# A change to a kernel

A Trainium2 kernel in raw Bass. Each change is traced through the code before it is run; then its result is given, and at the end why.

## The inputs

The reference program's inputs, by name, type and shape:

~~~text
x: float32 [32, 128, 128]
ctx_1024: float32 [32, 77, 128]
mask_Bx1xSxS2_ff1: float32 [32, 1, 128, 77]
L0_attn_Wq: float32 [128, 128]
L0_attn_Wk: float32 [128, 128]
L0_attn_Wv: float32 [128, 128]
L0_attn_Wo: float32 [128, 128]
L0_attn_gn_weight: float32 [128]
L0_attn_gn_bias: float32 [128]
L0_xattn_wq_w: float32 [128, 128]
L0_xattn_wq_b: float32 [128]
L0_xattn_wk_w: float32 [128, 128]
L0_xattn_wk_b: float32 [128]
L0_xattn_wv_w: float32 [128, 128]
L0_xattn_wv_b: float32 [128]
L0_xattn_wo_w: float32 [128, 128]
L0_xattn_wo_b: float32 [128]
L0_ffn_ln1_g: float32 [128]
L0_ffn_ln1_b: float32 [128]
L0_ffn_attn_w: float32 [128, 128]
L0_ffn_ln2_g: float32 [128]
L0_ffn_ln2_b: float32 [128]
L0_ffn_gate_w: float32 [8, 128]
L0_ffn_gate_proj: float32 [8, 512, 128]
L0_ffn_up_proj: float32 [8, 512, 128]
L0_ffn_down_proj: float32 [8, 128, 512]
L1_attn_W_write: float32 [128, 128]
L1_attn_W_read: float32 [128, 128]
L1_attn_decay: float32 []
L1_attn_log_alpha: float32 []
L1_xattn_Wq: float32 [128, 128]
L1_xattn_Wk: float32 [128, 128]
L1_xattn_Wv: float32 [128, 128]
L1_xattn_Wp: float32 [128, 128]
L1_xattn_bp: float32 [128]
L1_xattn_lq1: float32 [4]
L1_xattn_lk1: float32 [4]
L1_xattn_lq2: float32 [4]
L1_xattn_lk2: float32 [4]
L1_xattn_subln_w: float32 [8]
L1_ffn_Wg: float32 [8, 128]
L1_ffn_W1: float32 [8, 256, 128]
L1_ffn_W2: float32 [8, 128, 256]
L1_ffn_W3: float32 [8, 256, 128]
~~~

## The kernel

This version passes the check below. Parts that the changes do not touch are left out, as marked.

~~~python
import math
from collections import namedtuple
from contextlib import ExitStack
import concourse.bass as bass
import numpy as np
from concourse import mybir
F32 = mybir.dt.float32
F16 = mybir.dt.float16
BF16 = mybir.dt.bfloat16
I32 = mybir.dt.int32
ALU = mybir.AluOpType
ACT = mybir.ActivationFunctionType
AX = mybir.AxisListType
P = 128
EPS = 1e-5
def build(nc, D, out):
    NB, S, C = D["x_tok"].shape[1], D["x_T"].shape[2], D["x_T"].shape[0]
    SK = D["ctx_T"].shape[2]
    GB = 4
    NG = NB // GB
    GN = GB * S
    NE0, I0 = D["gate_T"].shape[1], D["gate_T"].shape[2]
    NE1, I1 = D["w1_T"].shape[1], D["w1_T"].shape[2]
    CAP = NB * S // NE1
    NEG = 1e9
    with ExitStack() as ctx:
        def sb(name, shape, dt=F32, scope=ctx):
            return scope.enter_context(nc.sbuf_tensor(name, shape, dt))
        def signal(name):
            return ctx.enter_context(nc.semaphore(name))
        ps = ctx.enter_context(nc.psum_tensor("ps", [P, 8, 512], F32))
        x_tok = sb("x_tok_sb", [P, NB, C])
        x_Tp = sb("x_T_sb", [P, NB * S + 8])
        x_T = x_Tp[:, 8:].rearrange("p (b t) -> p b t", b=NB)
        ctx_T = sb("ctx_T_sb", [P, NB, SK])
        proj = sb("proj_sb", [P, D["proj"].shape[1], P])
        cols = sb("cols_sb", [P, D["cols"].shape[1]])
        rows = sb("rows_sb", [P, 2, P])
# ... lines 39 to 44 stand in the diff
        mv = sb("mv", [P, NB, 2])
        veps = sb("veps", [P, NB])
        rstd = sb("rstd", [P, NB])
        minus_half = sb("minus_half", [P, P])
        expert_w = sb("expert_w", [P, 3 * max(NE0 * I0, NE1 * I1)])
        filler = sb("filler", [P, 512], F16)
        gate_pad = sb("gate_pad_sb", [P, D["gate_pad"].shape[1]])
# ... lines 52 to 54 left out
        ident, headavg, diffs, causal, below, ones, mean8, same, before16 = [mats[:, i, :] for i in range(9)]
        iotas = picks[:, 14:14 + P]
        tokens = picks[:, 14 + P:14 + P + NB // 2]
        expert_of = picks[:, 30 + P:38 + P]
        powers = picks[:, 38 + P:38 + P + 27]
        less = picks[:, 65 + P:73 + P]
# ... lines 61 to 70 left out
        def W(n):
            return proj[:, PJ[n], :]
        def col(n):
            return cols[:, CO[n]:CO[n] + 1]
# ... lines 75 to 80 left out
        def signals(stage, names):
            return namedtuple(stage, names)(*[signal(f"{stage}_{n}") for n in names.split()])
# ... lines 83 to 85 left out
            kind = namedtuple(stage, names)
            return kind(*(*old, *fresh)[:len(names)]), kind(*(*stood, *[0] * len(names))[:len(names)])
        class Link:
            def __init__(self, e, done, before=0):
                self.e, self.done, self.n = e, done, before
            def __call__(self, ins):
                ins.then_inc(self.done, 1)
# ... lines 93 to 99 stand in the diff
        normed = signal("x_normalized")
        LN_AT = {"ret": 0, "x0": NG, "moe": 2 * NG, "fin": 4 * NG, "mem": 5 * NG, "x1": 6 * NG, "choice": 7 * NG}
        NORMED = {"ret": 0, "x0": NG, "fin": 2 * NG, "mem": 3 * NG, "x1": 4 * NG, "choice": 5 * NG}
        xT_full, xT_free = signal("x_T_turned"), signal("x_T_renewed")
        RENEWED = {"ret": 0, "fin": NG, "mem": 2 * NG}
        def keep_busy(e, bank, times):
            for _ in range(times):
                e.matmul(ps[:, bank, :], filler[:, 0:P], filler[:, :], start=True, stop=True)
        def layer_stats(e, at, G, src):
# ... lines 109 to 111 left out
            e.wait_ge(N.stats, at + 1)
# ... lines 113 to 115 left out
        def layer_rstd(e, at, G):
            e.wait_ge(N.aggr, at + 1)
            e.tensor_scalar(veps[:, group(G)], mv[:, group(G), 1], EPS, None, ALU.add).then_inc(N.eps, 1)
            e.wait_ge(N.eps, at + 1)
            e.tensor_tensor(rstd[:, group(G)], veps[:, group(G)], minus_half[:, 0:GB], ALU.pow).then_inc(N.rstd, 1)
        def normalize(e, at, G, src, dst):
            e.wait_ge(N.rstd, at + 1)
# ... lines 123 to 132 left out
        def add_to_x(e, G, summand, times=1.0):
# ... lines 134 to 137 left out
        def loads_sync(e):
            e.dma_start(proj[:, :, :], D["proj"]).then_inc(L.proj, 16)
            e.dma_start(x_T[:, 0:16, :], D["x_T"][:, 0:16, :]).then_inc(L.x_T0, 16)
            e.dma_start(x_T[:, 16:32, :], D["x_T"][:, 16:32, :]).then_inc(L.x_T1, 16)
            e.dma_start(picks[:, :], D["picks"]).then_inc(L.picks, 16)
            e.dma_start(cols[:, :], D["cols"]).then_inc(L.cols, 16)
            e.dma_start(mats[:, :, :], D["mats"]).then_inc(L.mats, 16)
            e.dma_start(decay_T[:, :, :], D["decay"]).then_inc(L.decay, 16)
# ... lines 146 to 151 stand in the diff
            e.dma_start(lams[:, :, :], D["lams"]).then_inc(L.later, 16)
            e.dma_start(gate_f.rearrange("p (e i) -> p e i", e=NE0), D["gate_T"]).then_inc(L.moe0, 16)
            e.dma_start(up_f.rearrange("p (e i) -> p e i", e=NE0), D["up_T"]).then_inc(L.moe0, 16)
            e.dma_start(down_f.rearrange("p (e k c) -> p e k c", e=NE0, c=C), D["down_T"]).then_inc(L.moe0, 16)
        R = signals("ret", "full7 free7 scored masked av y_copied ystat yaggr moments step root affine "
                    "out added")
# ... lines 158 to 167 left out
        def setup_gpsimd(e):
            e.memset(filler[:, :], 1.0).then_inc(setup, 1)
            e.wait_ge(L.picks, 16)
# ... lines 171 to 174 left out
        def ret_tensor(e):
            def project(G, which):
                n = 3 * G + which
                bank = 6 + n % 2
                if n >= 2:
                    e.wait_ge(R.free7, n - 1)
# ... lines 181 to 189 left out
                ins.then_inc(R.full7, 1)
            def scores(b):
# ... lines 192 to 195 left out
                e.wait_ge(R.free7, 3 * G + 2)
# ... lines 197 to 200 left out
                ins.then_inc(R.scored, 1)
            def values(b):
                G, i = divmod(b, GB)
                e.wait_ge(R.masked, 2 * b + 2)
                e.wait_ge(R.free7, 3 * G + 3)
# ... lines 206 to 225 left out
            e.wait_ge(L.mats, 16)
# ... lines 227 to 245 left out
        def ret_vector(e):
# ... lines 247 to 251 left out
            e.wait_ge(L.decay, 16)
            for b in range(NB):
                e.wait_ge(R.scored, b + 1)
# ... lines 255 to 291 left out
        def ret_scalar(e):
            def project(G, which):
# ... lines 294 to 296 left out
                e.wait_ge(R.full7, n + 1)
# ... lines 298 to 310 left out
                ins.then_inc(R.free7, 1)
            def affine(G):
                for b in range(G * GB, (G + 1) * GB):
                    ins = e.activation(yT[:, b, :], yT[:, b, :], ACT.Identity, scale=y_scale[:, b:b + 1],
                                       bias=y_bias[:, b:b + 1])
                ins.then_inc(R.affine, 1)
            e.wait_ge(L.picks, 16)
# ... lines 318 to 321 left out
            for b in range(NB + 1):
                G, i = divmod(b, GB)
                if i == 0 and G >= 1:
                    e.wait_ge(R.av, b)
                    e.copy(yT[:, group(G - 1), :], bank4(4 + (G - 1) % 2)).then_inc(R.y_copied, 1)
# ... lines 327 to 332 left out
            for G in range(NG + 2):
                if G + 1 < NG:
                    affine(G + 1)
                if G >= 2:
                    g = G - 2
                    e.wait_ge(xT_full, RENEWED["ret"] + g + 1)
                    e.copy(x_T[:, group(g), :], bank4(4 + g % 2)).then_inc(xT_free, 1)
        def ret_gpsimd(e):
            e.wait_ge(setup, HALF)
            for G in range(NG):
                layer_rstd(e, LN_AT["ret"] + G, G)
# ... lines 344 to 350 stand in the diff
        WIN, STEP = 27, 25
        c_qT = sb("x0_qT", [P, 2, GN], scope=x0_scope)
        c_kB = sb("x0_kB", [P, 2, 4, GB, SK], scope=x0_scope)
        c_V = sb("x0_V", [P, 2, 3, GB, C], scope=x0_scope)
        c_rep = sb("x0_ctx", [P, 2, GB, 3, P], scope=x0_scope)
        c_t = sb("x0_t", [P, 2, 8 * SK], scope=x0_scope)
# ... lines 357 to 365 stand in the diff
        qbias = sb("x0_qbias", [P, 1], scope=x0_scope)
        kbias = sb("x0_kbias", [P, 4], scope=x0_scope)
        x0_scope.close()
        Q_FACTOR = 1.0 / (NEG * math.sqrt(8.0))
        NU = 2 * NB
# ... lines 371 to 386 stand in the diff
                if n:
                    e.wait_ge(X.free7, n)
                if what == "q":
                    ins = e.matmul(ps[:, 7, :], W("x0_q"), x_T[:, group(G), :], start=True, stop=True)
                elif what == "k":
                    ins = e.matmul(ps[:, 7, 0:GB * SK], W("x0_k"), ctx_T[:, group(G), :], start=True, stop=True)
                elif what in ("V0", "V1", "V2"):
                    if what == "V0":
                        e.wait_ge(x0_in[G % 2], 16 * (G // 2 + 1))
                    for i in range(GB):
                        ins = e.matmul(ps[:, 7, i * C:(i + 1) * C], c_rep[:, G % 2, i, int(what[1]), :], W("x0_v"),
                                       start=True, stop=True)
                elif what == "out":
# ... lines 400 to 405 stand in the diff
                    ins = turn(e, 7, x_tile(G))
                ins.then_inc(X.full7, 1)
            def scores(u):
                b, half = divmod(u, 2)
                G, i = divmod(b, GB)
                if u >= 2:
                    e.wait_ge(X.sc_free, u - 1)
                if half == 0 and i == 0:
                    e.wait_ge(X.free7, USE7["k", G] + 1)
                for g in (2 * half, 2 * half + 1):
# ... lines 416 to 418 left out
                ins.then_inc(X.scored, 1)
            def turn_shifted(u):
                e.wait_ge(X.soft, u + 1)
                if u:
                    e.wait_ge(X.exped, u)
                for n in range(2):
                    for T in range(3):
                        ins = e.transpose(ps[:, 4 + n, T * S:(T + 1) * S],
                                          c_d[:, u % 2, T, 4 * n:4 * n + 4, :].rearrange("p j k -> p (j k)"), ident)
                ins.then_inc(X.turned, 1)
            def values(b):
                G, i = divmod(b, GB)
# ... lines 431 to 448 stand in the diff
            scores(0)
            scores(1)
# ... lines 451 to 468 stand in the diff
            def masked(u):
                b, half = divmod(u, 2)
                e.wait_ge(X.scored, u + 1)
                e.tensor_tensor(c_t[:, u % 2, :].rearrange("p (g j k) -> p g j k", g=2, j=4),
                                ps[:, 2 * half:2 * half + 2, 0:4 * SK].rearrange("p g (j k) -> p g j k", j=4),
                                c_mask[:, b:b + 1, :].unsqueeze(1).broadcast_to([P, 2, 4, SK]),
                                ALU.mult).then_inc(X.sc_free, 1)
            def negative(u):
                e.wait_ge(X.sc_free, u + 1)
                if u >= 3:
                    e.wait_ge(X.soft, u - 2)
                e.scalar_tensor_tensor(c_r[:, u % 3, :], c_t[:, u % 2, :], 0.0, c_t[:, u % 2, :], ALU.is_equal,
                                       ALU.subtract).then_inc(X.negated, 1)
            def lowest(u):
                e.wait_ge(X.negated, u + 1)
                if u >= 2:
# ... lines 485 to 501 stand in the diff
                e.wait_ge(X.full7, n)
                add_to_x(e, G, bank4(7)).then_inc(X.free7, 1)
                e.wait_ge(X.free7, n)
# ... lines 505 to 510 stand in the diff
                m = b // 2 - 1
                paired = b % 2 == 1 and 0 <= m < NB // 2
                if b == GB:
                    e.wait_ge(L.mask, 32)
                if b < NB:
                    masked(2 * b)
                if 0 <= 2 * b - 1 < NU:
                    lowest(2 * b - 1)
                if paired:
# ... lines 520 to 531 stand in the diff
            def job7(what, G):
                if what == "out":
                    return
                s = G % 2
                e.wait_ge(X.full7, USE7[what, G] + 1)
                if what == "q":
                    if G == 0:
                        e.wait_ge(X.init, 2)
                    if G >= 2:
                        e.wait_ge(X.scored, 2 * GB * (G - 1))
                    ins = e.activation(c_qT[:, s, :], ps[:, 7, :], ACT.Identity, scale=Q_FACTOR, bias=qbias[:, 0:1])
                elif what == "k":
                    if G >= 2:
                        e.wait_ge(X.scored, 2 * GB * (G - 1))
                    for j in range(4):
                        ins = e.activation(c_kB[:, s, j, :, :], ps[:, 7, 0:GB * SK].rearrange("p (b k) -> p b k", b=GB),
                                           ACT.Identity, scale=picks[:, 2 + j:3 + j], bias=kbias[:, j:j + 1])
                elif what in ("V0", "V1", "V2"):
                    if G == 0:
                        e.wait_ge(X.zeroed, 2)
                    if G >= 2:
                        e.wait_ge(X.val_full, GB * (G - 1))
                    for j in range(4):
                        rows_j = slice(32 * j, 32 * j + 32)
# ... lines 556 to 579 stand in the diff
                    b = G * GB + i
                    ins = e.activation(x_tok[:, b, :], x_tok[:, b, :], ACT.Identity, scale=rstd[:, b:b + 1],
                                       bias=c_shift[:, b:b + 1])
                ins.then_inc(normed, 1)
            for what in ("q", "k", "V0", "V1", "V2"):
# ... lines 585 to 595 stand in the diff
                    exponentials(2 * b)
                if i == 3 and 0 <= G - 1 < NG:
                    normalized(G - 1)
                if second:
                    job7(*second)
        def x0_gpsimd(e):
            def windows(u):
# ... lines 603 to 605 left out
            def shifted(u):
                e.wait_ge(X.peak, u + 1)
                if u >= 2:
                    e.wait_ge(X.turned, u - 1)
                e.tensor_tensor(c_d[:, u % 2, :, :, 0:WIN], windows(u),
                                c_m[:, u % 2, :].unsqueeze(1).unsqueeze(3).broadcast_to([P, 3, 8, WIN]),
                                ALU.subtract).then_inc(X.soft, 1)
            def norm_shift(G):
                at = LN_AT["x0"] + G
                layer_rstd(e, at, G)
                e.tensor_scalar(c_shift[:, group(G)], mv[:, group(G), 0], -1.0, None, ALU.mult).then_inc(X.shift, 1)
                e.wait_ge(N.rstd, at + 1)
                e.wait_ge(X.shift, 2 * G + 1)
                e.tensor_tensor(c_shift[:, group(G)], c_shift[:, group(G)], rstd[:, group(G)],
                                ALU.mult).then_inc(X.shift, 1)
            e.memset(c_d[:, :, :, :, :], 0.0).then_inc(X.zeroed, 1)
            e.memset(c_V[:, :, :, :, :], 0.0).then_inc(X.zeroed, 1)
            e.wait_ge(L.later, LATER)
            e.wait_ge(X.zeroed, 1)
            for b in range(X_LAST):
                G, i = divmod(b, GB)
# ... lines 627 to 634 stand in the diff
                    norm_shift(G - 1)
        def x0_sync(e):
            e.dma_start(c_mask[:, 0:GB, :], D["mask"][:, 0:GB, :]).then_inc(L.mask, 16)
            for G in range(2):
                e.dma_start(c_rep[:, G, :, :, :], D["ctx_win"][:, group(G), :, :]).then_inc(x0_in[G], 16)
            e.wait_ge(L.mask, 16)
            e.dma_start(c_mask[:, GB:, :], D["mask"][:, GB:, :]).then_inc(L.mask, 16)
            for G in range(NG - 2):
                e.wait_ge(X.full7, USE7["V2", G] + 1)
                e.dma_start(c_rep[:, G % 2, :, :, :], D["ctx_win"][:, group(G + 2), :, :]).then_inc(x0_in[G % 2], 16)
        def x0_left(e):
            e.wait_ge(X.free7, len(USE7))
        A_NAMES = ("nat_full nat_free split tr_full exped val_full sums_in val_free full2 free2 full3 free3 mT_full mT_free "
                   "keys z squares rms cN biased init lam rows_out sums_out")
# ... lines 649 to 680 left out
        def heads_of(table, att):
            first = table[:, 256 * att:256 * att + 256].rearrange("p (t j k) -> p j t k", t=2, j=4)
            return first, table[:, 512 + 52 * att:564 + 52 * att].rearrange("p (j k) -> p j k", j=4)
        QUERY_BANKS = (0, 1, 7)
        def misc_of(w):
            G, i = divmod(w, GB)
            jobs = ((("q", G + 1), ("V4", G)), (("V0", G + 1), ("renew", G - 2)),
                    (("rms", G - 1), ("V1", G + 1)), (("out", G - 1), ("k", G + 2)))[i]
            made = ("q", "k", "V0", "V1", "V4")
# ... lines 690 to 710 left out
        def x1_tensor(e):
            def misc(w, what, g):
                bank = bank_of(what, g)
                e.wait_ge(emptied(what, g), empties(what, g))
                if 0 <= w < NB:
                    e.wait_ge(A.exped, AB.exped + 4 * w + 3)
# ... lines 717 to 742 left out
            def by_query(b, s, n, part):
# ... lines 744 to 746 left out
                first, rest = heads_of(a_kB[32 * g:32 * g + 32, G % 2, i, :], att)
                q_g = a_qT[32 * g:32 * g + 32, G % 2, i * S:(i + 1) * S]
                to = ps[:, QUERY_BANKS[u % 3], 0:4 * SK].rearrange("p (j k) -> p j k", j=4)
# ... lines 750 to 753 left out
                else:
                    e.matmul(to[:, :, 64:SK], q_g, rest, start=True, stop=True).then_inc(A.nat_full, 1)
            def by_key(b, s, at):
# ... lines 757 to 762 left out
                if at == 0:
                    if n >= 2:
                        e.wait_ge(A.exped, AB.exped + n - 1)
# ... lines 766 to 769 left out
                T = tiles[at]
# ... lines 771 to 789 left out
            def values(b, att, summing):
                G, i = divmod(b, GB)
                if att == 0 and summing == 0:
                    e.wait_ge(A.exped, AB.exped + 4 * b + 4)
                    for what in ("V0", "V1", "V4"):
                        e.wait_ge(emptied(what, G), empties(what, G) + 1)
                    if b:
                        e.wait_ge(A.val_free, AB.val_free + b)
                terms = ((2 * att, 0, 0), (2 * att + 1, 1, 0), (4, 2 + att, 1 + att))
                dest = slice((2 * att + summing) * S, (2 * att + summing + 1) * S)
                for T, v, m in terms:
                    rows_T = slice(0, T_ROWS[T])
                    for g in range(4):
                        ch = slice(32 * g, 32 * g + 32)
# ... lines 804 to 806 left out
                if att == 1 and summing == 1:
                    ins.then_inc(A.val_full, 1)
            def turn_peaks(b):
                if b:
                    e.wait_ge(A.exped, AB.exped + 4 * b)
# ... lines 812 to 818 left out
            e.wait_ge(A.init, AB.init + 3)
# ... lines 820 to 841 left out
        def x1_vector(e):
# ... lines 843 to 851 left out
            def values_of(what, G):
                src = bank4(bank_of(what, G))
                e.wait_ge(filled(what, G), fills(what, G) + 1)
                if G >= 2:
                    e.wait_ge(A.val_full, AB.val_full + GB * (G - 1))
# ... lines 857 to 864 left out
            def products(b):
# ... lines 866 to 869 left out
                e.scalar_tensor_tensor(a_t[:, b % 2, 1, :], ps[:, 6, 2 * S:3 * S], neg_lam[:, 0:1], a_L[:, b % 2, 0, :],
                                       ALU.mult, ALU.mult).then_inc(A.val_free, 1)
# ... lines 872 to 881 left out
            def add_up(G):
                e.wait_ge(A.biased, AB.biased + G + 1)
# ... lines 884 to 888 left out
            e.wait_ge(L.later, LATER)
            e.wait_ge(A.init, AB.init + 3)
# ... lines 891 to 919 left out
        def x1_scalar(e):
            def misc(what, G):
# ... lines 922 to 935 left out
                elif what == "k":
                    if G:
                        e.wait_ge(A.keys, AB.keys + G)
                    e.copy(a_kT[:, :, :], src[:, 0:GB * SK].rearrange("p (b k) -> p b k", b=GB)).then_inc(
                        emptied(what, G), 1)
                else:
                    e.copy(x_T[:, group(G), :], bank4(bank_of(what, G))).then_inc(emptied(what, G), 1)
            def exponentials(b, s):
# ... lines 944 to 946 left out
                if b >= 2:
                    e.wait_ge(A.val_full, AB.val_full + b - 1)
                T = 0 if s < 2 else 2
# ... lines 950 to 955 left out
                ins.then_inc(A.exped, 1)
# ... lines 957 to 963 left out
            def sums(b):
                e.wait_ge(A.val_full, AB.val_full + b + 1)
                if b >= 2:
                    e.wait_ge(A.val_free, AB.val_free + b - 1)
                    e.wait_ge(A.z, AB.z + 2 * (b - 1))
                e.copy(a_L[:, b % 2, :, :], ps[:, 6, :].rearrange("p (a t q) -> p a t q", a=2, t=2)[:, :, 1, :]).then_inc(
                    A.sums_in, 1)
            def peaks_in(b):
# ... lines 972 to 974 left out
                e.copy(a_mT[:, b % 2, :], ps[:, 4, 0:S]).then_inc(A.mT_free, 1)
            misc("q", 0)
            misc("k", 0)
            e.wait_ge(A.init, AB.init + 7)
            e.activation(lw[:, 10:12], lw[:, 8:10], ACT.Exp).then_inc(A.lam, 1)
            for w in range(-1, A_LAST):
# ... lines 981 to 984 left out
                jobs = [job for job in misc_of(w) if job]
# ... lines 986 to 997 left out
        def x1_gpsimd(e):
            def spread_keys(G, js):
# ... lines 1000 to 1002 left out
                for j in js:
                    a, h = divmod(j, 4)
                    c1 = 512 + 13 * j
                    to = a_kB[:, G % 2, :, 256 * a:256 * a + 256].rearrange("p b (t j k) -> p b t j k", t=2, j=4)
# ... lines 1007 to 1026 left out
            def combine(b):
                G, i = divmod(b, GB)
                q = slice(i * S, (i + 1) * S)
                e.wait_ge(A.val_free, AB.val_free + b + 1)
# ... lines 1031 to 1035 left out
            e.memset(a_part[:, :, :, :], 0.0).then_inc(A.init, 1)
            e.tensor_copy(ident16[:, :], ident).then_inc(A.init, 1)
# ... lines 1038 to 1042 left out
            e.tensor_copy(a_less[:, 512:616].rearrange("p (j k) -> p j k", j=8),
                          less.unsqueeze(2).broadcast_to([P, 8, 13])).then_inc(A.init, 1)
            e.wait_ge(A.init, AB.init + 1)
            e.wait_ge(L.later, LATER)
            spread_keys(0, range(8))
            for w in range(-1, A_LAST):
# ... lines 1049 to 1053 left out
                if i == 0 and 0 <= G - 1 < NG:
                    e.tensor_tensor(x_tok[:, group(G - 1), :], x_tok[:, group(G - 1), :],
                                    rows[:, 1:2, :].broadcast_to([P, GB, C]), ALU.add).then_inc(A.biased, 1)
# ... lines 1057 to 1060 left out
        def x1_sync(e):
            for G in range(2):
                e.dma_start(ctx_r[:, G, :, :], D["ctx_rep"][:, group(G), :]).then_inc(ctx_in[G], 16)
            for G in range(NG):
                if G + 2 < NG:
                    e.wait_ge(filled("V4", G), fills("V4", G) + 1)
                    e.dma_start(ctx_r[:, G % 2, :, :], D["ctx_rep"][:, group(G + 2), :]).then_inc(ctx_in[G % 2], 16)
# ... lines 1068 to 1070 left out
        def x1_left(e):
            e.wait_ge(emptied("renew", NG - 1), empties("renew", NG - 1) + 1)
# ... lines 1073 to 1180 left out
        def dense_scalar(e):
            for k in range(NG + 2):
                if k < NG:
# ... lines 1184 to 1186 left out
                    e.activation(nT[:, k % 2, :, :], bank4(k % 2), ACT.Identity, scale=col("ln1_g"),
                                 bias=col("ln1_b")).then_inc(M.nT, 1)
                if k >= 2:
# ... lines 1190 to 1193 left out
                    e.activation(tT[:, G % 2, :], ps[:, 4 + G % 2, :], ACT.Identity, scale=col("ln2_g"),
                                 bias=col("ln2_b")).then_inc(M.tT, 1)
# ... lines 1196 to 1211 left out
        def route_vector(e):
# ... lines 1213 to 1243 left out
            count, ntile, base, base2, first, before = [tl[:, i, :] for i in range(6)]
# ... lines 1245 to 1308 left out
        def route_tensor(e):
# ... lines 1310 to 1312 left out
            e.matmul(ps[:, 1, 0:NB * 8], ones, picked, start=True, stop=True).then_inc(M.counts_in, 1)
# ... lines 1314 to 1336 left out
        def tiles_tensor(e):
            at = {}
# ... lines 1339 to 1381 left out
        def tiles_scalar(e):
            def turn_out(j):
# ... lines 1384 to 1386 left out
                e.activation(xgT[:, j % NX, :], ps[:, 6, 0:P], ACT.Identity, scale=col("ln2_g"),
                             bias=col("ln2_b")).then_inc(M.xT, 1)
            def weights_in(j):
                at = e.value_load(exp_i[0:1, j:j + 1], min_val=0, max_val=(NE0 - 1) * I0)
# ... lines 1391 to 1393 left out
                e.copy(tile_w[:, j % 2, 1, :], up_f[:, bass.ds(at, I0)]).then_inc(M.wide, 1)
# ... lines 1395 to 1452 left out
        def mix_vector(e):
            at = LN_AT["fin"]
            for G in range(NG + 1):
# ... lines 1456 to 1465 left out
                if G >= 1:
                    normalize(e, at + G - 1, G - 1, x_tile(G - 1), x_tile(G - 1)).then_inc(normed, 1)
# ... lines 1468 to 1473 left out
        def mix_scalar(e):
            for G in range(NG):
                e.wait_ge(xT_full, RENEWED["fin"] + G + 1)
                e.copy(x_T[:, group(G), :], bank4(G % 2)).then_inc(xT_free, 1)
# ... lines 1478 to 1491 left out
        def memory_sync(e):
            e.dma_start(w1, D["w1_T"]).then_inc(L.moe1, 16)
            e.dma_start(w3, D["w3_T"]).then_inc(L.moe1, 16)
            e.dma_start(w2, D["w2_T"]).then_inc(L.moe1, 16)
        def memory_tensor(e):
            e.matmul(ps[:, 7, 0:P], W("w_write"), W("w_read"), start=True, stop=True).then_inc(Y.wc_full, 1)
# ... lines 1498 to 1531 left out
        def memory_scalar(e):
            e.activation(m_sm[:, 0:1], col("decay"), ACT.Exp, scale=-1.0).then_inc(Y.act, 1)
            e.activation(m_sm[:, 4:5], col("log_alpha"), ACT.Exp).then_inc(Y.act, 1)
# ... lines 1535 to 1538 left out
            for G in range(NG):
# ... lines 1540 to 1543 left out
                e.copy(vC[:, s, :, :], bank4(s)).then_inc(Y.v, 1)
            for g in range(NG):
                e.wait_ge(xT_full, RENEWED["mem"] + g + 1)
                e.copy(x_T[:, group(g), :], bank4(6 + g % 2)).then_inc(xT_free, 1)
# ... lines 1548 to 1630 left out
        def select_tensor(e):
            e.wait_ge(L.later, LATER)
# ... lines 1633 to 1677 left out
            e.matmul(ps[:, 4, 8:8 + NE1], ones, per_e[:, :], start=True, stop=True).then_inc(Z.answered, 1)
        def select_vector(e):
# ... lines 1680 to 1699 left out
            for k in range(K):
# ... lines 1701 to 1703 left out
                e.tensor_scalar(step_t[:, 0:1], ps[:, 3, k:k + 1], float(CAP), halves[:, k:k + 1],
                                ALU.is_ge, ALU.mult).then_inc(Z.half, 1)
                e.wait_ge(Z.half, k + 1)
# ... lines 1707 to 1743 left out
            for hf in range(2):
                w = slice(hf * n, (hf + 1) * n)
                e.tensor_tensor(c_hotH[:, w, :], iota16[:, 0:HI].unsqueeze(1).broadcast_to([P, n, HI]),
                                rk[:, 1, w].unsqueeze(2).broadcast_to([P, n, HI]), ALU.is_equal).then_inc(Z.hot_hi, 1)
                e.tensor_tensor(c_hotL[:, w, :], iota16[:, 0:LO].unsqueeze(1).broadcast_to([P, n, LO]),
                                rk[:, 0, w].unsqueeze(2).broadcast_to([P, n, LO]), ALU.is_equal).then_inc(Z.hot_lo, 1)
# ... lines 1750 to 1766 left out
            e.reciprocal(rsum[:, :], ps[:, 4, 8:8 + NE1]).then_inc(Z.rsum, 1)
        def select_scalar(e):
            e.wait_ge(Z.edge, 1)
            e.activation(eS[:, :], sA[:, :], ACT.Exp, bias=edge[:, NE1 + 1:NE1 + 2]).then_inc(Z.exp, 1)
# ... lines 1771 to 1823 left out
        def experts_scalar(e):
            for x in range(NE1):
                e.wait_ge(Z.xg_turned, x + 1)
                e.copy(c_xgT[:, x, :], ps[:, 4, :]).then_inc(Z.xT, 1)
                src = ps[:, 5, x * TILES * NE1:(x + 1) * TILES * NE1].rearrange("p (i e) -> p i e", e=NE1)
                e.wait_ge(Z.w_full, x + 1)
                e.activation(wS[:, x, :], src[:, :, x], ACT.Exp, bias=edge[:, x:x + 1]).then_inc(Z.w, 1)
# ... lines 1831 to 1835 left out
        def experts_vector(e):
# ... lines 1837 to 1854 left out
            at = LN_AT["choice"]
            for G in range(NG + 1):
# ... lines 1857 to 1859 left out
                if G >= 1:
                    normalize(e, at + G - 1, G - 1, x_tile(G - 1), x_tile(G - 1)).then_inc(normed, 1)
# ... lines 1862 to 1998 left out
def constants(S, C):
    f = np.float32
    gam = (f(1.0) - np.exp(np.linspace(math.log(1 / 32), math.log(1 / 512), 8, dtype=f))).astype(np.float64)
    s, t = np.arange(S)[:, None], np.arange(S)[None, :]
    decay = np.stack([np.where(t >= s, g ** np.maximum(t - s, 0), 0.0) for g in gam], 1).astype(f)
    p = np.arange(P)
    headavg = (p[:, None] // 16 == p[None, :] // 16) / 16.0
    mats = np.stack([np.eye(P), headavg, np.maximum(t - 1 - s, 0), (t > s) & (s > 0), s < t, np.ones((P, P)),
                     (p[:, None] // 8 == p[None, :] // 8) / 8.0, p[:, None] // 16 == p[None, :] // 16,
                     (p[:, None] // 16 == p[None, :] // 16) & (p[:, None] < p[None, :])],
                    1).astype(f)
    picks = np.concatenate([(p[:, None] % 32) // 16 == np.arange(2), (p[:, None] % 32) // 8 == np.arange(4),
                            (p[:, None] % 32) // 4 == np.arange(8), np.broadcast_to(p, (P, P)),
                            p[:, None] + 1 + P * np.arange(16), p[:, None] // 16 == np.arange(8),
                            np.broadcast_to(0.5 ** np.arange(27), (P, 27)),
                            -1.0 * ((p[:, None] % 32 < 24) & (p[:, None] % 8 == np.arange(8)))],
                           1).astype(f)
    head = p[None, :] % 32 // 8
    two, part = p[:, None] // 52, p[:, None] % 52 // 13
# ... lines 2018 to 2024 stand in the diff
    i = {k: np.asarray(v) for k, v in inputs.items()}
# ... lines 2026 to 2032 stand in the diff
            i["L0_xattn_wq_w"], i["L0_xattn_wk_w"], i["L0_xattn_wv_w"], i["L0_xattn_wo_w"],
            i["L0_ffn_attn_w"].T, i["L1_attn_W_write"], i["L1_attn_W_read"].T,
            i["L1_xattn_Wq"][order].T, i["L1_xattn_Wk"][order].T, i["L1_xattn_Wv"].T, i["L1_xattn_Wp"].T]
    rep = lambda v: np.broadcast_to(np.asarray(v).reshape(1, -1), (P, np.asarray(v).size))
    cols = [i["L0_attn_gn_weight"], i["L0_attn_gn_bias"], i["L0_xattn_wq_b"], i["L0_xattn_wk_b"],
            i["L0_ffn_ln1_g"], i["L0_ffn_ln1_b"], i["L0_ffn_ln2_g"], i["L0_ffn_ln2_b"],
            np.tile(i["L1_xattn_subln_w"], 16), rep(i["L1_attn_decay"])[:, 0], rep(i["L1_attn_log_alpha"])[:, 0],
            i["L0_xattn_wv_b"]]
    ctx = i["ctx_1024"].transpose(2, 0, 1)
    ctx_rep = np.concatenate([np.tile(ctx[:, :, 0:32], 4), np.tile(ctx[:, :, 32:64], 4), np.tile(ctx[:, :, 64:], 8)], 2)
    ctx_win = np.zeros((C, B, 3, 4, 32), ctx.dtype)
# ... lines 2044 to 2047 left out
    data = {
        "x_tok": i["x"].transpose(1, 0, 2), "x_T": i["x"].transpose(2, 0, 1),
        "ctx_T": ctx, "ctx_rep": ctx_rep, "ctx_win": ctx_win.reshape(C, B, 3, P), "mask": i["mask_Bx1xSxS2_ff1"][:, 0].transpose(1, 0, 2),
        "proj": np.stack(proj, 1), "cols": np.stack(cols, 1),
        "rows": np.stack([rep(i["L0_xattn_wo_b"]), rep(i["L1_xattn_bp"])], 1),
        "gates": np.stack([i["L0_ffn_gate_w"].T, i["L1_ffn_Wg"].T], 1),
        "lams": np.stack([rep(i["L1_xattn_" + n]) for n in ("lq1", "lk1", "lq2", "lk2")], 1),
        "gate_T": i["L0_ffn_gate_proj"].transpose(2, 0, 1), "up_T": i["L0_ffn_up_proj"].transpose(2, 0, 1),
# ... lines 2056 to 2062 stand in the diff
    for name, a in data.items():
        a = np.ascontiguousarray(a)
        arrays[name] = a
        D[name] = nc.dram_tensor(name, a.shape, mybir.dt.from_np(a.dtype), kind="ExternalInput").ap()
    out = nc.dram_tensor("out", (S, B, C), F32, kind="ExternalOutput").ap()
    build(nc, D, out)
    r = run_bass_kernel_spmd(nc, [arrays], core_ids=[0])
    return np.ascontiguousarray(r.results[0]["out"].transpose(1, 0, 2))
~~~

## The check

Each version is built for the chip and then run in the instruction-level simulator with its race detector on. The run must end, and the outputs must be finite and agree with the reference within bounds. A version can fail by a data race, a semaphore race, a deadlock, NaN or inf, wrong values, a read of memory that it has not written, or a refusal by the build. The simulator fills memory that was never written with NaN and refuses most reads of bytes that still belong to an earlier tile.

## Change 1, to the kernel above

~~~diff
--- before.py
+++ after.py
@@ -39,6 +39,8 @@
         gates = sb("gates_sb", [P, 2, 8])
         lams = sb("lams_sb", [P, 4, D["lams"].shape[2]])
         mats = sb("mats_sb", [P, D["mats"].shape[1], P])
+        summask = sb("summask_sb", [P, 2, 2, 32])
+        spread = sb("spread_sb", [P, 2, P])
         xmask = sb("xmask_sb", [P, 5, P])
         picks = sb("picks_sb", [P, D["picks"].shape[1]])
         stats = sb("stats", [P, NB, 6])
@@ -93,7 +95,7 @@
                 self.n += 1
                 self.e.wait_ge(self.done, self.n)
         L = signals("load", "proj x_T0 x_T1 picks cols mats decay x_tok later moe0 mask moe1")
-        LATER = 6 * 16
+        LATER = 8 * 16
         setup = signal("setup_done")
         FILLER, IOTA16, HALF, EDGE, VZERO = 1, 2, 3, 4, 5
         N = signals("ln", "stats aggr eps rstd")
@@ -146,6 +148,8 @@
             e.dma_start(x_tok[:, :, :], D["x_tok"]).then_inc(L.x_tok, 16)
             e.dma_start(ctx_T[:, :, :], D["ctx_T"]).then_inc(L.later, 16)
             e.dma_start(xmask[:, :, :], D["xmask"]).then_inc(L.later, 16)
+            e.dma_start(summask[:, :, :, :], D["summask"]).then_inc(L.later, 16)
+            e.dma_start(spread[:, :, :], D["spread"]).then_inc(L.later, 16)
             e.dma_start(rows[:, :, :], D["rows"]).then_inc(L.later, 16)
             e.dma_start(gate_pad[:, :], D["gate_pad"]).then_inc(L.later, 16)
             e.dma_start(gates[:, :, :], D["gates"]).then_inc(L.later, 16)
@@ -344,7 +348,7 @@
         def ret_left(e):
             e.wait_ge(xT_free, RENEWED["ret"] + NG)
         a_scope.close()
-        X = signals("x0", "full7 free7 scored sc_free negated peak soft turned exped val_full val_free raw cT biased "
+        X = signals("x0", "full7 free7 scored sc_free negated peak soft turned exped val_full inverse cT biased "
                     "init zeroed shift")
         x0_scope = ExitStack()
         x0_in = [signal("x0_even_landed"), signal("x0_odd_landed")]
@@ -357,9 +361,11 @@
         c_r = sb("x0_r", [P, 3, 8 * SK], scope=x0_scope)
         c_m = sb("x0_m", [P, 2, 8], scope=x0_scope)
         c_d = sb("x0_d", [P, 2, 3, 8, 32], scope=x0_scope)
-        c_pT = sb("x0_pT", [P, 2, 4, 3, S], scope=x0_scope)
-        c_over = sb("x0_over", [P, 2, S], scope=x0_scope)
-        c_raw = sb("x0_raw", [P, 2, 2, S], scope=x0_scope)
+        c_pT = sb("x0_pT", [P, 3, 4, 3, S], scope=x0_scope)
+        c_over = sb("x0_over", [P, S], scope=x0_scope)
+        c_wide = sb("x0_wide", [P, 2 * S], scope=x0_scope)
+        c_vb = sb("x0_value_bias", [P, P], scope=x0_scope)
+        c_bias = sb("x0_bias", [P, C], scope=x0_scope)
         c_cT = sb("x0_cT", [P, 2, GN], scope=x0_scope)
         c_shift = sb("x0_shift", [P, NB], scope=x0_scope)
         c_mask = sb("x0_mask", [P, NB, SK], scope=x0_scope)
@@ -371,16 +377,19 @@
         X_LAST = NB + 7
         def jobs7(b):
             G, i = divmod(b, GB)
-            jobs = ((("q", G + 1), ("k", G + 1)), (("V0", G + 1), ("V1", G + 1)), (("out", G - 1), ("V2", G + 1)),
-                    (("renew", G - 2), None))[i]
+            first, second = ((("q", G + 1), ("k", G + 1)), (("V0", G + 1), ("V1", G + 1)),
+                             (("out", G - 1), ("V2", G + 1)), (("renew", G - 2), None))[i]
             made = ("q", "k", "V0", "V1", "V2")
-            return [job if job and (0 < job[1] < NG if job[0] in made else 0 <= job[1] < NG) else None for job in jobs]
+            first, second = [job if job and (0 < job[1] < NG if job[0] in made else 0 <= job[1] < NG) else None
+                             for job in (first, second)]
+            m = b // 2 - 1
+            return first, ("spread", m) if b % 2 and 0 <= m < NB // 2 else None, second
         USE7 = {(what, 0): n for n, what in enumerate(("q", "k", "V0", "V1", "V2"))}
         for b_ in range(X_LAST):
             for job_ in jobs7(b_):
                 if job_:
                     USE7[job_] = len(USE7)
-        X_END = (len(USE7), len(USE7), *[NU] * 7, NB, NB // 2, NB // 2, NB // 2, NG, 2, 2, 2 * NG)
+        X_END = (len(USE7), len(USE7), *[NU] * 7, NB, NB // 2, NB // 2, NG, 4, 3, 2 * NG)
         def x0_tensor(e):
             def job7(what, G):
                 n = USE7[what, G]
@@ -400,6 +409,12 @@
                     e.wait_ge(X.cT, 2 * G + 2)
                     for i in range(GB):
                         ins = e.matmul(ps[:, 7, i * C:(i + 1) * C], c_cT[:, G % 2, i * S:(i + 1) * S], W("x0_o"),
+                                       start=True, stop=True)
+                elif what == "spread":
+                    m = G
+                    e.wait_ge(X.inverse, m + 1)
+                    for par in range(2):
+                        ins = e.matmul(ps[:, 7, par * S:(par + 1) * S], spread[:, par, :], c_over[:, :],
                                        start=True, stop=True)
                 else:
                     e.wait_ge(normed, NORMED["x0"] + G + 1)
@@ -431,18 +446,25 @@
                 e.wait_ge(X.exped, 2 * b + 2)
                 if i == 0:
                     e.wait_ge(X.free7, USE7["V2", G] + 1)
-                if b >= 2 and b % 2 == 0:
-                    e.wait_ge(X.val_free, b // 2)
-                for summing in range(2):
-                    at = (2 * (b % 2) + summing) * S
-                    for T in range(3):
-                        for g in range(4):
-                            ch = slice(32 * g, 32 * g + 32)
-                            ins = e.matmul(ps[ch, 6, at:at + S],
-                                           xmask[:, 4 if T else 3, ch] if summing else c_V[:, G % 2, T, i, ch],
-                                           c_pT[:, b % 2, g, T, :], start=T == 0, stop=T == 2)
+                par = b % 2
+                if b >= 2 and par == 0:
+                    e.wait_ge(X.cT, b // 2)
+                for T in range(3):
+                    for g in range(4):
+                        ch = slice(32 * g, 32 * g + 32)
+                        ins = e.matmul(ps[ch, 6, par * S:(par + 1) * S], c_V[:, G % 2, T, i, ch], c_pT[:, b % 3, g, T, :],
+                                       start=T == 0, stop=T == 2)
+                if par:
+                    for of in range(2):
+                        for T in range(3):
+                            for g in range(4):
+                                ins = e.matmul(ps[32 * g:32 * g + 32, 6, 2 * S:3 * S], summask[:, int(T > 0), of, :],
+                                               c_pT[:, (b - 1 + of) % 3, g, T, :],
+                                               start=of == 0 and T == 0, stop=of == 1 and T == 2)
                 ins.then_inc(X.val_full, 1)
             e.wait_ge(L.later, LATER)
+            e.wait_ge(X.init, 3)
+            e.matmul(ps[:, 6, 0:C], c_vb[:, :], W("x0_o"), start=True, stop=True).then_inc(X.zeroed, 1)
             job7("q", 0)
             job7("k", 0)
             keep_busy(e, 3, 16)
@@ -451,18 +473,20 @@
             for what in ("V0", "V1", "V2"):
                 job7(what, 0)
             for b in range(X_LAST):
-                first, second = jobs7(b)
+                first, middle, second = jobs7(b)
                 if 0 <= 2 * b - 1 < NU:
                     turn_shifted(2 * b - 1)
                 if first:
                     job7(*first)
+                if middle:
+                    job7(*middle)
                 if b + 1 < NB:
                     scores(2 * b + 2)
                     scores(2 * b + 3)
+                if b < NB:
+                    turn_shifted(2 * b)
                 if 0 <= b - 1 < NB:
                     values(b - 1)
-                if b < NB:
-                    turn_shifted(2 * b)
                 if second:
                     job7(*second)
         def x0_vector(e):
@@ -485,17 +509,18 @@
                     e.wait_ge(X.soft, u - 1)
                 e.tensor_reduce(c_m[:, u % 2, :], c_r[:, u % 3, :].rearrange("p (h k) -> p h k", h=8), AX.X,
                                 ALU.min).then_inc(X.peak, 1)
-            def pair_of_sums(m):
-                return ps[:, 6, :].rearrange("p (b t q) -> p b t q", b=2, t=2)
             def inverse_sums(m):
                 e.wait_ge(X.val_full, 2 * m + 2)
-                e.reciprocal(c_over[:, :, :], pair_of_sums(m)[:, :, 1, :]).then_inc(X.raw, 1)
+                if m:
+                    e.wait_ge(X.full7, USE7["spread", m - 1] + 1)
+                e.reciprocal(c_over[:, :], ps[:, 6, 2 * S:3 * S]).then_inc(X.inverse, 1)
             def contexts(m):
-                e.wait_ge(X.raw, m + 1)
-                if m >= 2:
-                    e.wait_ge(X.cT, m - 1)
-                e.tensor_tensor(c_raw[:, m % 2, :, :], pair_of_sums(m)[:, :, 0, :], c_over[:, :, :],
-                                ALU.mult).then_inc(X.val_free, 1)
+                G = m // 2
+                e.wait_ge(X.free7, USE7["spread", m] + 1)
+                if G >= 2:
+                    e.wait_ge(X.full7, USE7["out", G - 2] + 1)
+                q0 = 2 * S * (m % 2)
+                e.tensor_tensor(c_cT[:, G % 2, q0:q0 + 2 * S], ps[:, 6, 0:2 * S], c_wide[:, :], ALU.mult).then_inc(X.cT, 1)
             def add_up(G):
                 n = USE7["out", G] + 1
                 e.wait_ge(X.biased, G + 1)
@@ -505,6 +530,10 @@
                 layer_stats(e, LN_AT["x0"] + G, G, x_tile(G))
             e.tensor_scalar(qbias[:, :], col("xq_b"), Q_FACTOR, None, ALU.mult).then_inc(X.init, 1)
             e.tensor_scalar(kbias[:, :], picks[:, 2:6], col("xk_b"), None, ALU.mult).then_inc(X.init, 1)
+            e.tensor_scalar(c_vb[:, :], ones, col("xv_b"), None, ALU.mult).then_inc(X.init, 1)
+            e.wait_ge(X.zeroed, 3)
+            e.wait_ge(L.later, LATER)
+            e.tensor_tensor(c_bias[:, :], ps[:, 6, 0:C], rows[:, 0, :], ALU.add).then_inc(X.init, 1)
             e.wait_ge(L.mask, 16)
             for b in range(X_LAST):
                 G, i = divmod(b, GB)
@@ -520,12 +549,12 @@
                     inverse_sums(m)
                 if b < NB:
                     negative(2 * b)
-                if paired:
-                    contexts(m)
                 if b < NB:
                     masked(2 * b + 1)
                     lowest(2 * b)
                     negative(2 * b + 1)
+                if paired:
+                    contexts(m)
                 if i == 2 and 0 <= G - 1 < NG:
                     add_up(G - 1)
         def x0_scalar(e):
@@ -556,24 +585,20 @@
                         src = ps[rows_j, 7, :].rearrange("p (b g j d) -> p b g j d", b=GB, g=4, j=4)
                         dst = c_V[rows_j, s, int(what[1]), :, :].rearrange("p b (g j d) -> p b g j d", g=4, j=4)
                         ins = e.copy(dst[:, :, :, j, :], src[:, :, :, j, :])
+                elif what == "spread":
+                    if G:
+                        e.wait_ge(X.cT, G)
+                    ins = e.copy(c_wide[:, :], ps[:, 7, 0:2 * S])
                 else:
                     ins = e.copy(x_T[:, group(G), :], bank4(7))
                 ins.then_inc(X.free7, 1)
             def exponentials(u):
                 b, half = divmod(u, 2)
                 e.wait_ge(X.turned, u + 1)
-                if b >= 2:
-                    e.wait_ge(X.val_full, b - 1)
-                e.activation(c_pT[:, b % 2, 2 * half:2 * half + 2, :, :].rearrange("p g t q -> p g (t q)"),
+                if b >= 3:
+                    e.wait_ge(X.val_full, b - 1 if b % 2 else b - 2)
+                e.activation(c_pT[:, b % 3, 2 * half:2 * half + 2, :, :].rearrange("p g t q -> p g (t q)"),
                              ps[:, 4:6, 0:3 * S], ACT.Exp, scale=-NEG).then_inc(X.exped, 1)
-            def contexts(m):
-                G = m // 2
-                e.wait_ge(X.val_free, m + 1)
-                if G >= 2:
-                    e.wait_ge(X.full7, USE7["out", G - 2] + 1)
-                q0 = 2 * S * (m % 2)
-                e.activation(c_cT[:, G % 2, q0:q0 + 2 * S], c_raw[:, m % 2, :, :].rearrange("p b q -> p (b q)"),
-                             ACT.Identity, bias=col("xv_b")).then_inc(X.cT, 1)
             def normalized(G):
                 e.wait_ge(X.shift, 2 * G + 2)
                 for i in range(GB):
@@ -585,11 +610,11 @@
                 job7(what, 0)
             for b in range(X_LAST):
                 G, i = divmod(b, GB)
-                first, second = jobs7(b)
+                first, middle, second = jobs7(b)
                 if 0 <= 2 * b - 1 < NU:
                     exponentials(2 * b - 1)
-                if b % 2 == 1 and 0 <= b // 2 - 1 < NB // 2:
-                    contexts(b // 2 - 1)
+                if middle:
+                    job7(*middle)
                 if first:
                     job7(*first)
                 if b < NB:
@@ -627,8 +652,10 @@
                 if 0 <= 2 * b - 1 < NU:
                     shifted(2 * b - 1)
                 if i == 1 and G < NG:
+                    if G == 0:
+                        e.wait_ge(X.init, 4)
                     e.tensor_tensor(x_tok[:, group(G), :], x_tok[:, group(G), :],
-                                    rows[:, 0:1, :].broadcast_to([P, GB, C]), ALU.add).then_inc(X.biased, 1)
+                                    c_bias[:, :].unsqueeze(1).broadcast_to([P, GB, C]), ALU.add).then_inc(X.biased, 1)
                 if b < NB:
                     shifted(2 * b)
                 if i == 2 and 0 <= G - 1 < NG:
@@ -2018,7 +2045,14 @@
     in_win = (p[:, None] // 32 == head) & (p[:, None] % 32 < 27)
     xmask = np.stack([p[:, None] // 32 == head, (two == 0) & (part == head), (two == 1) & (part == head),
                       in_win, in_win & (p[:, None] % 32 >= 2)], 1).astype(f)
-    return decay, mats, picks, xmask
+    at = np.arange(32)[None, None, :]
+    of_pair = (at // 4 % 2 == np.arange(2)[None, :, None]) & (p[:, None, None] // 32 == at % 4)
+    valid = np.stack([p % 32 < 27, (p % 32 < 27) & (p % 32 >= 2)], 1)
+    summask = (valid[:, :, None, None] & of_pair[:, None]).astype(f)
+    to = p[None, None, :]
+    spread = ((p[:, None, None] // 32 == to // 32)
+              & (p[:, None, None] % 32 == 4 * np.arange(2)[None, :, None] + to % 32 // 8)).astype(f)
+    return decay, mats, picks, xmask, summask, spread
 def kernel(**inputs):
     import concourse.bacc as bacc
     from concourse.bass_utils import run_bass_kernel_spmd
@@ -2026,7 +2060,7 @@
     B, S, C = i["x"].shape
     order = np.array([(a * 16 + 4 * g + j) * 4 + d for g in range(4) for a in range(2) for j in range(4)
                       for d in range(4)])
-    decay, mats, picks, xmask = constants(S, C)
+    decay, mats, picks, xmask, summask, spread = constants(S, C)
     gate_pad = np.zeros((C, 15 + P), i["L1_ffn_Wg"].dtype)
     gate_pad[:, 15::16] = i["L1_ffn_Wg"].T
     proj = [i["L0_attn_Wq"].T, i["L0_attn_Wk"].T, i["L0_attn_Wv"].T, i["L0_attn_Wo"].T,
@@ -2056,7 +2090,7 @@
         "down_T": chunked(i["L0_ffn_down_proj"]),
         "w1_T": i["L1_ffn_W1"].transpose(2, 0, 1), "w3_T": i["L1_ffn_W3"].transpose(2, 0, 1),
         "w2_T": chunked(i["L1_ffn_W2"]),
-        "gate_pad": gate_pad, "decay": decay, "mats": mats, "picks": picks, "xmask": xmask,
+        "gate_pad": gate_pad, "decay": decay, "mats": mats, "picks": picks, "xmask": xmask, "summask": summask, "spread": spread,
     }
     nc = bacc.Bacc("TRN2", target_bir_lowering=False, num_devices=1)
     arrays, D = {}, {}
~~~

### Trace

1. Hunks in order.
- New SBUF `summask` [P,2,2,32] and `spread` [P,2,P]; two DMAs on `L.later`; LATER goes from 6*16 to 8*16.
- X loses `val_free` and `raw` and gains `inverse`.
- `c_pT` goes from 2 to 3 slots, `c_over` becomes [P,S], `c_raw` goes; `c_wide`, `c_vb` and `c_bias` are new.
- `jobs7` returns three jobs, with ("spread", m) in the middle; X_END is rewritten.
- Tensor: a spread job in bank 7; `values` puts contexts in bank 6 columns 0:256 and pair sums in 256:384; one matmul on `c_vb` increments `X.zeroed`; loop order is first, middle, second, with `values` after `turn_shifted(2b)`.
- Vector: a one-row reciprocal, `contexts` writing `c_cT`, and init steps 3 and 4.
- Scalar: a spread copy to `c_wide`, new `exponentials` waits, `contexts` removed, and loop order middle, first, second.
- GpSimd: adds `c_bias` in place of `rows`. Host: builds and passes the two tables.

2. LATER. Printed DMAs on `L.later`: ctx_T, xmask, summask, spread, rows, gate_pad, gates, lams. That is eight, 8*16 = 128. The wait needs the full total, so every one has landed. `D["summask"]` and `D["spread"]` exist through the `data` dict, and their shapes [P,2,2,32] and [P,2,128] match.

3. X_END. The names number 16: full7, free7, seven from scored to exped, val_full, inverse, cT, biased, init, zeroed, shift. The tuple has 2 + 7 + NB + NB/2 + NB/2 + NG + 4 + 3 + 2NG, also 16 entries. Init gets 4 from vector; zeroed gets 2 from GpSimd and 1 from tensor. The totals agree.

4. Who can meet waits on `X.zeroed`? GpSimd does `memset(c_d)` +1, `memset(c_V)` +1, then `wait_ge(X.zeroed, 1)`. Tensor adds +1 after `L.later` and `X.init` 3, with no printed wait on GpSimd. Scalar, at V0 of G=0, waits `X.zeroed` >= 2 after full7 >= 3. That full7 value comes from tensor after its own zeroed increment, so 2 can mean tensor plus the `c_d` memset only. The memset of `c_V` may then be unfinished while scalar copies into `c_V`. On a schedule where the memsets finish early the value is already 3. This is a possible semaphore race with a data race behind it; whether it is met depends on timing and on how increments from two engines are judged.

5. `c_vb` and `c_bias`. Vector writes `c_vb` (init 3); tensor waits 3, then writes bank 6 columns 0:128. Vector waits zeroed 3 (the total), reads PSUM plus `rows` after LATER, and writes `c_bias` (init 4). GpSimd waits init 4 before its first read. Vector reads one PSUM operand and one SBUF operand, which is legal. The next bank 6 write is `values(0)`, which waits exped 2; that chain passes through vector's `masked(0)` and `lowest(0)`, both issued after the `c_bias` op, and `lowest` feeds `soft`. Vector is strict FIFO, and its outputs feed that chain, so the read of bank 6 is done.

6. Bank 6 accumulation. For b even and then odd, contexts use disjoint columns, each with its own start at T=0. Sums start at of=0, T=0 and end at of=1, T=2 per quadrant, without an interleaved start in that quadrant. With loops ordered T then g, each quadrant has its own zero region, so the groups in different quadrants do not clear each other. A later start clears bits only and keeps the data of finished groups. Closed.

7. Sums. `values(b)` for even b waits cT b/2. For b=2 this is cT 1, from `contexts(0)`. Vector `contexts(0)` runs at b=3 and needs free7 of spread 0. Tensor runs `values(2)` at loop b=3, after middle spread 0, so that order works. `inverse_sums(0)` waits val_full 2; `values(1)` is at tensor b=2. Consistent.

8. USE7 numbering with the third job. NB=32 (x_T slices 0:16 and 16:32), NG=8. Initial q, k, V0, V1, V2 = 0..4. b=0: q1=5, k1=6. b=1: V0,1=7, middle None since m=-1, V1,1=8. b=2: out -1 is dropped, V2,1=9. b=3: renew -2 is dropped, spread 0 = 10. b=4: q2=11, k2=12. b=5: G=1, i=1, first is ("V0",2)=13, middle is spread 1 = 14, V1,2 = 15.

9. Bank 7 handover at b=3. Tensor waits free7 10, then spread 0 raises full7 to 11. Scalar has middle only; it waits full7 11 and raises free7 to 11. Fine.

10. Bank 7 handover at b=5. Tensor order is `if first: job7(*first)` and then `if middle: job7(*middle)`.
- V0,2 waits free7 >= 13 (met after k2) and raises full7 to 14.
- Spread 1 waits `e.wait_ge(X.free7, n)` with n=14. That fourteenth free7 is the release of V0,2, made by scalar's `job7("V0", 2)`.
- Scalar order is `if middle: job7(*middle)` first. It waits `X.full7` >= USE7["spread",1]+1 = 15. Its V0 call stands after that in the same program.
- full7 stands at 14, since tensor cannot issue spread 1.

11. Can anything else raise either semaphore? Vector increments free7 only in `add_up(G)`, after its own full7 wait: out 0 is the first job of b=6, number 16. Its wait is full7 >= 17, unreachable here. So tensor waits for scalar and scalar waits for tensor. No timing avoids it. Had it passed, b=7 has first None (renew -1), and b=11 would meet the same order with renew 0.

12. Remaining places. `exponentials(u)` for b=3 waits val_full 2, for b=4 also 2; slot 1 (b=4) was last read by `values(1)`, and slot 0 (b=3) by `values(0)` and the sums in `values(1)`. Both are covered. `c_over` rewriting waits full7 of the former spread; `c_wide` rewriting waits cT m. `c_cT` slot reuse waits for out G-2. The spread matmul waits inverse m+1. All hold.

13. Weighing. The circular wait at b=5 between tensor (free7 >= 14) and scalar (full7 >= 15) is certain on every schedule. The `X.zeroed` sharing from step 4 is earlier in the program but depends on timing and on the detector. The forecast is that the run stops with tensor and scalar blocked, with a semaphore race as the second candidate.

Verdict before the run: it deadlocks (chance of passing: 3 in 100).

### Result

The version failed with a semaphore race.

~~~text
SemaphoreRace: Pool (I-20186) waits for semaphore $148 x0_zeroed >= 1, which can be met by Pool (I-20182) (incremented it to 1) and also by PE (I-940) (incremented it to 3): on hardware the wait may pass after either.
~~~

## Trying a fix

Step 4: Pool's `wait_ge(X.zeroed, 1)` (I-20186) wants its `c_d` memset (I-20182), but PE's unordered bias matmul (I-940) also increments x0_zeroed. The matmul needs its own semaphore; scalar's wait for 2 is cured too. Step 10's `first`/`middle` inversion on scalar must be mended as well.

~~~diff
--- before.py
+++ after.py
@@ -350,5 +350,5 @@
         a_scope.close()
         X = signals("x0", "full7 free7 scored sc_free negated peak soft turned exped val_full inverse cT biased "
-                    "init zeroed shift")
+                    "init zeroed shift bias_in")
         x0_scope = ExitStack()
         x0_in = [signal("x0_even_landed"), signal("x0_odd_landed")]
@@ -390,5 +390,5 @@
                 if job_:
                     USE7[job_] = len(USE7)
-        X_END = (len(USE7), len(USE7), *[NU] * 7, NB, NB // 2, NB // 2, NG, 4, 3, 2 * NG)
+        X_END = (len(USE7), len(USE7), *[NU] * 7, NB, NB // 2, NB // 2, NG, 4, 2, 2 * NG, 1)
         def x0_tensor(e):
             def job7(what, G):
@@ -465,5 +465,5 @@
             e.wait_ge(L.later, LATER)
             e.wait_ge(X.init, 3)
-            e.matmul(ps[:, 6, 0:C], c_vb[:, :], W("x0_o"), start=True, stop=True).then_inc(X.zeroed, 1)
+            e.matmul(ps[:, 6, 0:C], c_vb[:, :], W("x0_o"), start=True, stop=True).then_inc(X.bias_in, 1)
             job7("q", 0)
             job7("k", 0)
@@ -532,5 +532,5 @@
             e.tensor_scalar(kbias[:, :], picks[:, 2:6], col("xk_b"), None, ALU.mult).then_inc(X.init, 1)
             e.tensor_scalar(c_vb[:, :], ones, col("xv_b"), None, ALU.mult).then_inc(X.init, 1)
-            e.wait_ge(X.zeroed, 3)
+            e.wait_ge(X.bias_in, 1)
             e.wait_ge(L.later, LATER)
             e.tensor_tensor(c_bias[:, :], ps[:, 6, 0:C], rows[:, 0, :], ALU.add).then_inc(X.init, 1)
@@ -614,8 +614,8 @@
                 if 0 <= 2 * b - 1 < NU:
                     exponentials(2 * b - 1)
+                if first:
+                    job7(*first)
                 if middle:
                     job7(*middle)
-                if first:
-                    job7(*first)
                 if b < NB:
                     exponentials(2 * b)
~~~

Only Pool now increments `X.zeroed`, and the vector wait follows PE's single `X.bias_in` increment. Scalar takes bank 7 jobs in the order of `USE7`, so full7 14 and free7 14 are reached at b=5. X has 17 names and 17 end counts, as before the change. The remaining risk is that left-out code of the next stage reuses these semaphores by position, or that an ordering fault lay behind the first stop; both look small. Chance of passing: 85 in 100.

The patched version passed the check.

The run confirms that the patched version passes as a whole; it was not run on a chip. Both repairs were tried together, so no run shows the hang at b=5 or tests the swap of `first` and `middle` alone. The move to `X.bias_in` cures the reported fault and adds no wait, since vector still waits for the same matmul. Nothing of the change is given up; on scalar the spread copy now follows the V0 copy.

## Why change 1 failed

For a wait for at least a count, an increment that it did not count is safe when it is ordered after the wait or after the increments that the wait counted. PE's was ordered after neither. In the starting kernel's printed lines only Pool's two memsets raised `X.zeroed`, in program order.

Values on a chip could be harmed (not run): the `c_V` memset could still be writing and erase values that scalar had copied.

The trace in hindsight. Step 4 found the shared semaphore, the unordered PE increment and the weakened scalar wait. It quoted `wait_ge(X.zeroed, 1)` but worked out only scalar's wait for 2. The wait for 1, the one reported, can be met by Pool's `c_d` memset or by PE's matmul alone. The step also ended by leaving the race to timing and to how the increments are judged, which is false for this check: the missing order is enough.

Step 13 went wrong in the same way. It ranked this fault second as one that "depends on timing and on the detector". The check lists a semaphore race as a failure in itself, so a missing order between PE and Pool suffices even when the counts arrive in the harmless order. That wait stands before Pool's loop, while the hang needs b=5, so the race is met first.

The deadlock of steps 10 and 11 recounts correctly for the failing version, though no run reached it. In the patched version scalar takes V0 before the spread job at b=5, as tensor and `USE7` do, and the run ended.

To carry over. When a change adds an increment from a second engine to an existing semaphore, check, for each wait below the total, that every increment it does not count is ordered after the wait or after the increments that it counts. A missing order is a failure of this check whatever the timing, and it ranks ahead of a hang that lies later in the program.
